# A change to a kernel

A Trainium2 kernel in raw Bass. Each change is traced through the code before it is run; then its result is given, and at the end why.

## The inputs

From the reference program:

~~~python
kernel_name = 'mk_hybrid_d1_jaxref_r8_e373a1'
~~~

The reference program's inputs, by name, type and shape:

~~~text
L0_attn_a_x: float32 [2, 1024, 128]
L0_attn_a_W_q: float32 [128, 1024]
L0_attn_a_W_k: float32 [128, 1024]
L0_attn_a_W_v: float32 [128, 1024]
L0_attn_a_content_bias: float32 [16, 64]
L0_attn_a_relative_bias: float32 [16, 64]
L0_attn_a_W_rel: float32 [64, 64]
L0_attn_a_b_rel: float32 [64]
L0_attn_a_W_o: float32 [1024, 128]
L0_attn_a_b_o: float32 [128]
L0_attn_b_w_qkv: float32 [128, 384]
L0_attn_b_b_qkv: float32 [384]
L0_attn_b_w_out: float32 [128, 128]
L0_attn_b_b_out: float32 [128]
L0_ffn_W_r: float32 [128, 128]
L0_ffn_W_k: float32 [128, 128]
L0_ffn_W_v: float32 [128, 128]
L0_ffn_mu_r: float32 [128]
L0_ffn_mu_k: float32 [128]
~~~

## The kernel

This version passes the check below. Parts that the changes do not touch are left out, as marked.

~~~python
from contextlib import ExitStack
import numpy as np
import concourse.bass as bass
from concourse import mybir
P = 128
E = 128
NB, NT = 2, 1024
BLK = NT // P
H, D = 16, 64
NP_ = H // 2
CH = 512
CB = CH // P
NC = NB * NT // CH
HALVES = NT // CH
HALO = 16
SUB = 32
WIN = SUB + 2 * HALO
NW = CH // SUB
CK = CH + 2 * HALO
KH = CK // 2
SIDE = WIN
EDGE = HALO + SIDE
XC = CK + 2 * SIDE
NX = NW + 2
HB, DB = 16, 8
PARTS = 3
KROWS = PARTS * PARTS * DB
EPS = 1e-5
INF = 10000.0
SCALE = 1.0 / float(np.sqrt(np.float32(H * D)))
ALU = mybir.AluOpType
ACT = mybir.ActivationFunctionType
AX = mybir.AxisListType
# ... lines 34 to 44 left out
        for blk in range(CB):
# ... lines 46 to 60 left out
def layouts(i):
# ... lines 62 to 67 left out
    return {
# ... lines 69 to 75 left out
        "brel": np.tile(a["L0_attn_a_b_rel"], 2)[:, None],
# ... lines 77 to 82 left out
class NormSems:
    def __init__(self, sem, name):
        (self.st, self.mv, self.lnv, self.rstd, self.xh, self.t_ps, self.t_ev) = (
            sem(f"{name}_{n}") for n in ("st", "mv", "lnv", "rstd", "xh", "t_ps", "t_ev"))
class FfnSet:
    def __init__(self, sem, name, bank, xh, out, mix, prev, k, e, s, stats):
        self.bank, self.xh, self.out, self.mix, self.prev, self.k, self.e, self.s = bank, xh, out, mix, prev, k, e, s
        self.stat, self.mv, self.lnv, self.rstd = stats
        self.ln = NormSems(sem, name)
        (self.s_prev, self.s_mix, self.s_r_ps, self.s_k_ps, self.s_relu, self.s_sq, self.s_exp, self.s_one, self.s_sig,
         self.s_v_ps, self.s_gate, self.s_out) = (
            sem(f"{name}_{n}") for n in "prev mix r_ps k_ps relu sq exp one sig v_ps gate out".split())
def program(nc, ins, out_dram, split_dram, rq_dram):
    ctx = ExitStack()
    with ctx:
        def sb(name, shape, dt=F32):
            return ctx.enter_context(nc.sbuf_tensor(name, shape, dt))
        def sem(name):
            return ctx.enter_context(nc.semaphore(name))
        ps = ctx.enter_context(nc.psum_tensor("ps", [P, 8, 512], F32))
        x_tok = sb("x_tok", [P, NB * BLK, E])
        ident = sb("ident", [P, P])
# ... lines 105 to 113 left out
        wr_t = sb("wr_t_sb", [P, E])
        wk_t = sb("wk_t_sb", [P, E])
        wv2_t = sb("wv2_t_sb", [P, E])
# ... lines 117 to 160 left out
        x1 = sb("x1", [P, CB, E])
        xh = sb("xh", [P, CB, E])
        fx = sb("fx", [P, NB, NT + 1])
        x_mid = x_tok
        second = lambda lo, hi: arena[:, 12288 + lo * CH:12288 + hi * CH]
        pair_of = lambda v: v.rearrange("p (a t) -> p a t", a=2)
        blocks_of = lambda v: v.rearrange("p (k e) -> p k e", e=E)
        F = [FfnSet(sem, "f0", 5, xh[:], x1[:], sb("fmix", [P, 2, CH])[:], sb("fprev", [P, 2, CH])[:],
                    sb("fk", [P, CH])[:], sb("fe", [P, CH])[:], sb("fs", [P, CH])[:], (stat, mv, lnv, rstd)),
             FfnSet(sem, "f1", 1, blocks_of(second(0, 1)), blocks_of(second(1, 2)), pair_of(second(2, 4)),
                    pair_of(second(4, 6)), xT[:, 0, 0:CH], second(6, 7), second(7, 8),
                    (stat[:, CB:], mv[:, CB:], lnv[:, CB:], rstd[:, CB:]))]
        x3t = arena[:, 12288:12800]
# ... lines 174 to 193 left out
        lnb = NormSems(sem, "b")
        ln_end = [NormSems(sem, f"end{b}") for b in range(NB)]
        f_exp, f_relu, f_gate = F[0].s_exp, F[0].s_relu, F[0].s_gate
# ... lines 197 to 201 left out
        (wf_done, den_act, ln_done, r_act, r_free, item_ps, item_done, b_bias) = map(sem, names)
        out_stored = [sem(f"out_stored{k}") for k in range(NB)]
        stack_in, rqx_in, z_ev, g_done = ([sem(f"{n}{s}") for s in range(2)]
                                                  for n in ("stack_in", "rqx_in", "z_ev", "g_done"))
# ... lines 206 to 217 left out
        def zh_view(v, par):
            return zh[:, par::2, 2 * v * SUB:(2 * v + 2) * SUB].rearrange("p g (w t) -> p w g t", w=2)
        def ln_stats(d, f, q, n, src):
            d.memset(idle[:, 0:1], 0.0)
            for blk in range(CB):
                ins_ = d.bn_stats(f.stat[:, blk, :], src(blk))
            ins_.then_inc(q.st, 1)
            d.wait_ge(q.st, n + 1)
            d.memset(idle[:, 1:2], 0.0)
            for blk in range(CB):
                ins_ = d.bn_aggr(f.mv[:, blk, :], f.stat[:, blk, :])
            ins_.then_inc(q.mv, 1)
        def ln_apply(d, f, q, n, src):
            d.wait_ge(q.mv, n + 1)
            d.wait_ge(q.rstd, n + 1)
            for blk in range(CB):
                ins_ = d.tensor_scalar(f.xh[:, blk, :], src(blk), f.mv[:, blk, 0:1], f.rstd[:, blk:blk + 1], ALU.subtract, ALU.mult)
            ins_.then_inc(q.xh, 1)
        def ln_act(a, f, q, n):
            a.wait_ge(q.mv, n + 1)
            a.activation(f.lnv[:, 0:CB], f.mv[:, 0:CB, 1], ACT.Ln, bias=eps[:, 0:1]).then_inc(q.lnv, 1)
            a.wait_ge(q.lnv, n + 1)
            a.activation(f.rstd[:, 0:CB], f.lnv[:, 0:CB], ACT.Exp, scale=-0.5).then_inc(q.rstd, 1)
        def fx_at(b, hf, back=0):
            return fx[:, bass.ds(b, 1), bass.ds(hf * CH + 1 - back, CH)].rearrange("p a t -> p (a t)")
        def ffn_turn(t, f, n):
            t.wait_ge(f.ln.xh, n + 1)
            t.wait_ge(f.s_exp, n + START)
            for blk in range(CB):
                mm = t.transpose(ps[:, f.bank, blk * P:(blk + 1) * P], f.xh[:, blk, :], ident[:])
            mm.then_inc(f.ln.t_ps, 1)
        def ffn_key_gate(t, f, n):
            t.wait_ge(f.s_mix, n * 2 + 2)
            t.wait_ge(f.s_relu, n + START)
            t.matmul(ps[:, f.bank + 1, :], wk_t[:], f.mix[:, 1, :], start=True, stop=True).then_inc(f.s_k_ps, 1)
            t.wait_ge(f.ln.t_ev, n + 1)
            for blk in range(CB):
                mm = t.matmul(ps[:, f.bank, blk * P:(blk + 1) * P], f.mix[:, 0, blk * P:(blk + 1) * P], wr_t[:], start=True, stop=True)
            mm.then_inc(f.s_r_ps, 1)
        def ffn_value(t, f, n):
            t.wait_ge(f.s_sq, n + 1)
            t.wait_ge(f.s_gate, n + START)
            for blk in range(CB):
                mm = t.matmul(ps[:, f.bank + 2, blk * P:(blk + 1) * P], f.k[:, blk * P:(blk + 1) * P], wv2_t[:], start=True, stop=True)
            mm.then_inc(f.s_v_ps, 1)
        def ffn_turned(a, f, n, b, hf):
            a.wait_ge(f.ln.t_ps, n + 1)
            a.copy(fx_at(b, hf), ps[:, f.bank, :]).then_inc(f.ln.t_ev, 1)
        def relu_square(a, f, n):
            a.wait_ge(f.s_k_ps, n + 1)
            a.wait_ge(f.s_v_ps, n + START)
            a.activation(f.k, ps[:, f.bank + 1, :], ACT.Relu).then_inc(f.s_relu, 1)
            a.wait_ge(f.s_relu, n + 1 + START)
            a.activation(f.k, f.k, ACT.Square).then_inc(f.s_sq, 1)
        def ffn_act(a, f, n):
            relu_square(a, f, n)
            a.wait_ge(f.s_r_ps, n + 1)
            a.wait_ge(f.s_one, n + START)
            a.activation(f.e, ps[:, f.bank, :], ACT.Exp, scale=-1.0).then_inc(f.s_exp, 1)
        def ffn_mix(d, f, n, b, hf):
            d.wait_ge(f.ln.t_ev, n + 1)
            for k in (1, 0):
                d.tensor_scalar(f.prev[:, k, :], fx_at(b, hf, 1), mu_rest[:, k:k + 1], None, ALU.mult).then_inc(f.s_prev, 1)
            for m, k in enumerate((1, 0)):
                d.wait_ge(f.s_prev, n * 2 + m + 1)
                d.scalar_tensor_tensor(f.mix[:, k, :], fx_at(b, hf), mu[:, k:k + 1], f.prev[:, k, :], ALU.mult, ALU.add).then_inc(f.s_mix, 1)
        def ffn_sigmoid(d, f, n):
            d.wait_ge(f.s_exp, n + 1 + START)
            d.tensor_scalar(f.s, f.e, 1.0, None, ALU.add).then_inc(f.s_one, 1)
            d.wait_ge(f.s_one, n + 1 + START)
            d.reciprocal(f.s, f.s).then_inc(f.s_sig, 1)
        def ffn_gate(d, f, n, res, dst):
            d.wait_ge(f.s_sig, n + 1)
            d.wait_ge(f.s_v_ps, n + 1 + START)
            d.tensor_tensor(f.s, ps[:, f.bank + 2, :], f.s, ALU.mult).then_inc(f.s_gate, 1)
            d.wait_ge(f.s_gate, n + 1 + START)
            d.tensor_tensor(dst, f.s.rearrange("p (k e) -> p k e", e=E), res, ALU.add).then_inc(f.s_out, 1)
        QUARTERS = [(F[1 - b], hf + (NC if b == 1 else 0), b, hf) for b in range(NB) for hf in range(HALVES)]
        def in_order(text, **parts):
            for word in text.split():
                parts[word[:-1]](*QUARTERS[int(word[-1])])
        def end_stats(d, b):
            d.memset(idle[:, 0:1], 0.0)
            for blk in range(b * BLK, (b + 1) * BLK):
                ins_ = d.bn_stats(stat[:, blk, :], x_mid[:, blk, :])
            ins_.then_inc(ln_end[b].st, 1)
            d.wait_ge(ln_end[b].st, 1)
            for blk in range(b * BLK, (b + 1) * BLK):
                ins_ = d.bn_aggr(mv[:, blk, :], stat[:, blk, :])
            ins_.then_inc(ln_end[b].mv, 1)
# ... lines 308 to 313 left out
        WU_BANKS, WVO_BANKS = (6, 7, 0, 1), (2, 3, 6, 7)
        START, START_DMA = 1, 16
        RF = 5
        first = {
            "sp": (parts_stored, rq_stored, *out_stored),
            "pool": (rot_done, norm_done, b_rot, g_done[0], g_done[1]),
            "pe": (s_ps, pt_ps, pv_ps, y_ps, k_ps, b_qk_t, *(f.s_v_ps for f in F)),
            "act": (q_ev, k_ev, pt_ev, b_rqt, b_hi, b_exp, b_mid, exp_done, *(f.s_exp for f in F), *(f.s_relu for f in F)),
            "dve": (u_ev, x1_done, s_masked, b_qkv, b_elu, b_r1, b_lo, *(f.s_gate for f in F), *(f.s_one for f in F)),
# ... lines 323 to 328 left out
        NI = NB * NP_ // 2
        ACT_LIST = [0, 1, 2, 4, 5, 6, 8, 9, 10, 12, 13, 15, 14]
        NA = len(ACT_LIST)
        ITEMS = [("U", 0), ("U", 1), ("U", 2), ("U", 3), ("O", 0), ("U", 4), ("U", 5), ("O", 1), ("U", 6)]
        PER = len(ITEMS)
        def turn_no(i, s):
            return 2 * i + s
        def items_of(it):
            if isinstance(it, int) and it == 0:
                return [x for x in ITEMS if x[0] == "U"], 0
            return ITEMS, it * PER - 2
        def before(i, s):
            return (i, 0) if s else (i - 1, 1)
        def if_any(eng, s, n):
            if not isinstance(n, int) or n > 0:
                eng.wait_ge(s, n)
# ... lines 345 to 362 left out
        def behind(eng, s, per, c):
            if not isinstance(c, int):
                eng.wait_ge(s, (c - 1) * per + START)
# ... lines 366 to 520 left out
        def _(pe):
# ... lines 522 to 557 left out
            def pe_chunk(c, back):
# ... lines 559 to 586 left out
                def turn_probs(p):
                    t.wait_ge(norm_done, c * NP_ + p + 1 + START)
                    t.wait_ge(pt_ev, c * NP_ + p + START)
                    for blk in range(CB):
                        mm = t.transpose(ps[:, 7, blk * P:(blk + 1) * P], pr[:, p % 2, blk].rearrange("p h w -> p (h w)"), ident[:])
                    mm.then_inc(pt_ps, 1)
                def values_out(blk):
                    t.wait_ge(ze_ev, c * 8 + 2 * blk + 2)
                    t.wait_ge(zo_ev, c * 8 + 2 * blk + 2)
                    dst = ps[:, 4, blk * P:(blk + 1) * P]
                    for h in range(H):
                        t.matmul(dst, zh[:, h, blk * P:(blk + 1) * P], wvo[:, h, :], start=(h == 0), stop=False)
                    mm = t.matmul(dst, ones[:], bo[:], start=False, stop=True)
                    if blk == CB - 1:
                        mm.then_inc(y_ps, 1)
# ... lines 602 to 605 left out
                    for k in range(4 * k5, min(4 * k5 + 4, NX)):
                        mm = t.transpose(ps[:, bank, (k % 4) * P:(k % 4 + 1) * P], xc[:, k * SUB:k * SUB + P], ident[:])
                    mm.then_inc(xw_ps, 1)
                steps = pe_background(c - 1) if back else [nothing] * (NW // 2 + 2)
                t.wait_ge(xc_ready, c + 1)
                proj(0)
                behind(t, b_rqt, 1, c)
# ... lines 613 to 625 left out
                    if p >= 2:
                        turn_probs(p - 2)
                    scores(p)
                turn_probs(NP_ - 2)
                turn_probs(NP_ - 1)
                t.wait_ge(s_masked, c * NP_ + NP_ + START)
                t.wait_ge(pt_ev, c * NP_ + NP_ + START)
                t.wait_ge(q_ev, c * NP_ + NP_ + START)
                t.wait_ge(u_ev, c * NP_ + NP_ + START)
                t.wait_ge(k_ev, c * NP_ + NP_ + START)
                for v in range(NW // 2):
                    if v >= 2:
                        t.wait_ge(ze_ev, c * 8 + v - 1)
# ... lines 639 to 644 left out
                                          xw[rows, w + 2 * (1 - par), :], pt[rows, :, w * SUB:(w + 1) * SUB], start=True, stop=True)
                            if w2:
                                mm.then_inc(pv_ps, 1)
                    if v < NW // 2 - 1:
                        steps[v + 1]()
                    if v % 2 and v > 1:
                        values_out(v // 2 - 1)
                steps[NW // 2]()
                values_out(CB - 1)
                steps[NW // 2 + 1]()
            def pe_background(n):
                def turn_out():
                    t.wait_ge(b_rqt, n + START)
                    t.wait_ge(b_hi, 2 * n + START)
                    t.wait_ge(b_r1, 2 * n + START)
                    ffn_turn(t, F[0], n)
                def turn_mid():
                    t.wait_ge(lnb.xh, n + 1)
                    t.wait_ge(f_exp, n + 1 + START)
                    for blk in range(CB):
                        mm = t.transpose(ps[:, 5, blk * P:(blk + 1) * P], xh[:, blk, :], ident[:])
                    mm.then_inc(lnb.t_ps, 1)
                def project(side):
                    t.wait_ge((lnb.t_ev, f_relu, f_gate)[side], n + 1 + (START if side else 0))
                    for blk in range(CB):
                        mm = t.matmul(ps[:, 5 + side, blk * P:(blk + 1) * P], x3t[:, blk * P:(blk + 1) * P],
                                      wqkv[:, side * E:(side + 1) * E], start=True, stop=True)
                    mm.then_inc(b_qkv_ps, 1)
                def projections():
                    for side in range(3):
                        project(side)
                def turn_qk():
                    t.wait_ge(b_elu, n + 1 + START)
                    t.wait_ge(b_qkv, n * 3 + 3 + START)
                    for side in range(2):
                        for blk in range(CB):
                            mm = t.transpose(ps[:, 6 + side, blk * P:(blk + 1) * P], qkv[:, side, blk], ident[:])
                        mm.then_inc(b_qk_t, 1)
                def turn_rotated():
                    t.wait_ge(b_rot, n * 2 + 1 + START)
                    for blk in range(CB):
                        mm = t.transpose(ps[:, 5, blk * P:(blk + 1) * P], rq[:, blk, :], ident[:])
                    mm.then_inc(b_rq_t, 1)
                return [nothing, turn_out, lambda: ffn_key_gate(t, F[0], n), lambda: ffn_value(t, F[0], n), nothing,
                        turn_mid, projections, nothing, turn_qk, turn_rotated]
            def den(s, gi, ih, bank):
                h, jb = gi % 2, gi // 2
                return t.matmul(ps[:, bank, :], ks[0:KROWS, s, h, jb * P:(jb + 1) * P],
                                qs[0:KROWS, s, h, ih * 512:(ih + 1) * 512], start=True, stop=True)
            def den_a(i, s, n):
                no = turn_no(i, s) * NA + n
                bank = 2 * ((s * NA + n) % 2)
# ... lines 697 to 712 left out
            def item(i, s, k):
                items, base = items_of(turn_no(i, s))
                kind, j = items[k]
                bank = 4 + (s + k) % 2
                if_any(t, item_done, base + k - 1)
                if kind == "U":
                    mm = den(s, 4 * (j // 2) + 3, j % 2, bank)
                else:
                    mm = output(*before(i, s), j, bank)
                mm.then_inc(item_ps, 1)
            def z(i, s, jb, ih):
                it, m = turn_no(i, s), jb // 2
                t.wait_ge(r_act, it * NA + 3 * m + (2 if jb % 2 == 0 else 3 if m < 3 else 4))
                if jb % 2:
                    lst, base = items_of(it)
                    t.wait_ge(item_done, base + lst.index(("U", 2 * m + ih if m < 3 else 6)) + 1)
                for h in range(2):
                    mm = t.matmul(ps[D * h:D * (h + 1), 6 + ih, :], wf[:, s, h, jb].rearrange("p a d -> p (a d)"),
                                  r_buf[:, 4 * (m % 2) + 2 * (jb % 2) + h, ih * 512:(ih + 1) * 512],
                                  start=(jb == 0), stop=(jb == BLK - 1))
                return mm
            ORDER = ["u a a z z u a z z", "u u a a z z u a z z", "u a a z z u a z z a", "u a a z z u a z z"]
            def next_turn(i, s):
                return (i, 1) if s == 0 else (i + 1, 0)
            def turn_pe(i, s):
                it = turn_no(i, s)
                more = s == 0 or not isinstance(i, int) or i < NI - 1
                lst, _ = items_of(it)
                ahead_a = [(i, s, n) for n in range(3, NA)] + ([(*next_turn(i, s), n) for n in range(3)] if more else [])
                ahead_u = [(i, s, k) for k in range(2, len(lst))] + ([(*next_turn(i, s), k) for k in range(2)] if more else [])
                done, waited = 0, False
                for m in range(4):
                    for x in ORDER[m].split():
                        if x in ("a", "u"):
                            if not {"a": ahead_a, "u": ahead_u}[x]:
                                continue
                            which = {"a": ahead_a, "u": ahead_u}[x].pop(0)
                            if which[1] != s and not waited:
                                t.wait_ge(stack_in[which[1]], (which[0] + 1) * 192)
                                waited = True
                            {"a": den_a, "u": item}[x](*which)
                        elif x == "z":
                            if done == 0:
                                t.wait_ge(wf_done, it + 1)
                                pi, ps_ = before(i, s)
                                if_any(t, z_ev[ps_], pi + 1)
                            mm = z(i, s, done // 2, done % 2)
                            done += 1
                            if done % 4 == 0:
                                mm.then_inc(r_free, 1)
            def ahead():
                t.wait_ge(stack_in[0], 192)
                t.wait_ge(x1_done, NC + START)
                item(0, 0, 0)
                for n in range(3):
                    den_a(0, 0, n)
            chunks(t, pe_chunk, pe_background, ahead)
            t.wait_ge(b_rqt, NC + START)
            item(0, 0, 1)
            t.wait_ge(b_r1, 2 * NC + START)
            turns(t, turn_pe)
            parts_pe = dict(turn=lambda f, n, b, hf: ffn_turn(t, f, n), key=lambda f, n, b, hf: ffn_key_gate(t, f, n),
# ... lines 775 to 785 left out
        def _(act):
# ... lines 787 to 805 left out
            def act_chunk(c, back):
                def evac_proj(p):
                    a.wait_ge(q_ps, c * NP_ + p + 1)
                    a.wait_ge(s_ps, c * NP_ + max(p - 1, 0) + START)
                    a.activation(qt[0:D, p % 2, 0, :], ps[0:D, 0, :], ACT.Identity, bias=cb_pair[0:D, p:p + 1])
                    a.activation(qt[D:P, p % 2, 1, :], ps[D:P, 0, :], ACT.Identity, bias=cb_pair[D:P, p:p + 1]).then_inc(q_ev, 1)
                    a.wait_ge(k_ps, c * NP_ + p + 1 + START)
                    for par in range(2):
                        rows = slice(D * par, D * par + D)
                        ins_ = a.activation(kt[rows, p % 2, par, :].rearrange("p (a t) -> p a t", a=2), ps[rows, 3:5, 0:KH],
                                            ACT.Identity, bias=brel[rows, 0:1])
                    ins_.then_inc(k_ev, 1)
                def exp_s(p):
                    a.wait_ge(sub_done, c * NP_ + p + 1)
                    a.wait_ge(pt_ps, c * NP_ + max(p - 1, 0) + START)
                    a.activation(pr[:, p % 2], sm[:, p % 2], ACT.Exp, scale=SCALE).then_inc(exp_done, 1)
                def evac_probs(p):
                    a.wait_ge(pt_ps, c * NP_ + p + 1 + START)
                    a.copy(pt[:, p, :], ps[:, 7, :]).then_inc(pt_ev, 1)
                def evac_windows(k5):
                    a.wait_ge(xw_ps, c * 5 + k5 + 1)
                    if k5 == 0:
                        a.wait_ge(pv_ps, c * 16 + START)
                    n = min(4, NX - 4 * k5)
                    a.copy(xw[:, 4 * k5:4 * k5 + n, :], ps[:, 5 + k5 % 3, 0:n * E].rearrange("p (w e) -> p w e", w=n)).then_inc(xw_ev, 1)
                steps = act_background(c - 1) if back else [nothing] * (NW // 2 + 2)
                evac_proj(0)
                for k5 in range(3):
                    evac_windows(k5)
# ... lines 835 to 838 left out
                behind(a, b_qk_t, 2, c)
                behind(a, b_r1, 2, c)
                for p in range(NP_ + 1):
                    if p >= 1:
                        exp_s(p - 1)
                    if p > 0 and p + 1 < NP_:
                        evac_proj(p + 1)
                    if p >= 2:
                        evac_probs(p - 2)
                evac_probs(NP_ - 1)
                steps[0]()
                for v in range(NW // 2):
                    a.wait_ge(pv_ps, c * 16 + 2 * v + 1 + START)
                    a.wait_ge(y_ps, c + START)
                    a.copy(zh_view(v, 0), ps[:, 2 * (v % 2), :].rearrange("p (w g t) -> p w g t", w=2, g=NP_)).then_inc(ze_ev, 1)
                    steps[v + 1]()
                steps[NW // 2 + 1]()
            def act_background(n):
                b, hf = n // HALVES, n % HALVES
                def turned():
                    a.wait_ge(lnb.t_ps, n + 1)
                    a.copy(x3t, ps[:, 5, :]).then_inc(lnb.t_ev, 1)
                def exp_neg():
                    for side in range(2):
                        a.wait_ge(b_min, n * 2 + side + 1)
                        a.activation(qk_neg[:, side], qk_neg[:, side], ACT.Exp).then_inc(b_exp, 1)
                def split():
                    a.wait_ge(parts_stored, n * 32 + START_DMA)
                    for side in range(2):
                        a.wait_ge(b_qk_t, n * 2 + side + 1 + START)
                        a.copy(parts[:, side, 0, :], ps[:, 6 + side, :]).then_inc(b_hi, 1)
                    for side in range(2):
                        a.wait_ge(b_r1, n * 2 + side + 1 + START)
                        a.copy(parts[:, side, 1, :], rest[:, side, :]).then_inc(b_mid, 1)
                def rotated():
                    a.wait_ge(b_rq_t, n + 1)
                    a.copy(rqt, ps[:, 5, :]).then_inc(b_rqt, 1)
                def first():
                    a.wait_ge(rq_stored, n * 16 + START_DMA)
                    ffn_act(a, F[0], n)
                return [lambda: ln_act(a, F[0], F[0].ln, n), lambda: ffn_turned(a, F[0], n, b, hf), first, nothing,
                        lambda: ln_act(a, F[0], lnb, n), turned, exp_neg, nothing, split, rotated]
            def parts_of(s, n):
                k = (s * NA + n) % 2
                gi = ACT_LIST[n]
                r = r_buf[:, gi % 8, :]
                if gi == 15:
                    return ps[:, 2 * k, :], r[:, 512:1024]
                return ps[:, 2 * k:2 * k + 2, :].rearrange("p a t -> p (a t)"), r
            def log(i, s, n):
                no = turn_no(i, s) * NA + n
                src, dst = parts_of(s, n)
                a.wait_ge(den_act, no + 1)
                a.wait_ge(r_free, turn_no(i, s) * 4 + ACT_LIST[n] // 4 - 1 + RF)
                a.activation(dst, src, ACT.Ln).then_inc(ln_done, 1)
            def inv(i, s, n):
# ... lines 895 to 912 left out
            def ahead():
                log(0, 0, 0)
                for n in range(2):
                    log(0, 0, n + 1)
                    inv(0, 0, n)
# ... lines 918 to 921 left out
            def gate(f, n, b, hf):
                a.wait_ge(f.s_r_ps, n + 1)
                a.wait_ge(f.s_gate, n + START)
                a.activation(f.e, ps[:, f.bank, :], ACT.Sigmoid).then_inc(f.s_exp, 1)
            parts_act = dict(turned=lambda f, n, b, hf: ffn_turned(a, f, n, b, hf),
                             square=lambda f, n, b, hf: relu_square(a, f, n), gate=gate)
            in_order("turned0 square0", **parts_act)
            end_rstd(a, 1)
            a.wait_ge(rq_stored, NC * 16 + START_DMA)
            in_order("gate0 turned1 turned2 square1 gate1 square2 gate2 turned3 square3 gate3", **parts_act)
        @block.vector
        def _(dve):
# ... lines 934 to 967 left out
            def dve_chunk(c, back):
# ... lines 969 to 975 left out
                def mask_max(p):
                    d.wait_ge(s_ps, c * NP_ + p + 1 + START)
                    d.wait_ge(exp_done, c * NP_ + max(p - 1, 0) + START)
                    src = ps[:, 5 + p % 2, :].rearrange("p (k h w) -> p k h w", h=2, w=WIN)
                    for par in range(2):
                        ins_ = d.scalar_tensor_tensor(sm[:, p % 2, :, par, :], src[:, :, par, :], head_const[:, 2 * p + par:2 * p + par + 1],
                                                      mask[:, bass.ds(hf, 1)].rearrange("p a k w -> p (a k) w"), ALU.add, ALU.add)
                    ins_.then_inc(s_masked, 1)
                    d.wait_ge(s_masked, c * NP_ + p + 1 + START)
                    d.tensor_reduce(mx[:, p % 2, :], sm[:, p % 2].rearrange("p k h w -> p (k h) w"), AX.X, ALU.max).then_inc(mx_done, 1)
                def total(p):
                    d.wait_ge(exp_done, c * NP_ + p + 1 + START)
                    d.tensor_reduce(tot[:, p % 2, :], pr[:, p % 2].rearrange("p k h w -> p (k h) w"), AX.X, ALU.add).then_inc(sum_done, 1)
                    d.wait_ge(sum_done, c * NP_ + p + 1)
                    d.wait_ge(norm_done, c * NP_ + max(p - 1, 0) + START)
                    d.reciprocal(rtot[:, p % 2, :], tot[:, p % 2, :]).then_inc(rec_done, 1)
                steps = dve_background(c - 1) if back else [nothing] * (NW // 2 + 2)
                d.wait_ge(k_ps, c * NP_ + START)
                if back:
                    d.wait_ge(xw_ps, c * 5)
                d.tensor_copy(xc[:], xT[:, bass.ds(b, 1), bass.ds(hf * CH, XC)].rearrange("p a t -> p (a t)")).then_inc(xc_ready, 1)
                behind(d, b_exp, 2, c)
                behind(d, b_elu, 1, c)
# ... lines 999 to 1006 left out
                        total(p - 1)
                    if p < NP_:
                        mask_max(p)
                steps[0]()
                for v in range(NW // 2):
                    d.wait_ge(pv_ps, c * 16 + 2 * v + 2 + START)
                    d.wait_ge(y_ps, c + START)
                    d.tensor_copy(zh_view(v, 1), ps[:, 2 * (v % 2) + 1, :].rearrange("p (w g t) -> p w g t", w=2, g=NP_)).then_inc(zo_ev, 1)
                    steps[v + 1]()
                d.wait_ge(y_ps, c + 1 + START)
                d.tensor_tensor(x1[:], ps[:, 4, :].rearrange("p (k e) -> p k e", e=E), x_tok[:, bass.ds(c * CB, CB), :],
                                ALU.add).then_inc(x1_done, 1)
            def dve_background(n):
                b, hf = n // HALVES, n % HALVES
                x_c = x_mid[:, bass.ds(n * CB, CB), :]
                mid = lambda k: x_mid[:, bass.ds(n * CB + k, 1), :].rearrange("p a e -> p (a e)")
                bias = lambda side: bqkv[:, side * E:(side + 1) * E].unsqueeze(1).broadcast_to([P, CB, E])
                def norm_in():
                    d.wait_ge(x1_done, n + 1 + START)
                    ln_stats(d, F[0], F[0].ln, n, lambda k: x1[:, k, :])
                    ln_apply(d, F[0], F[0].ln, n, lambda k: x1[:, k, :])
                def mix():
                    d.wait_ge(b_rot, 2 * n + START)
                    ffn_mix(d, F[0], n, b, hf)
                def gate_norm():
                    ffn_gate(d, F[0], n, x1[:], x_c)
                    d.wait_ge(F[0].s_out, n + 1)
                    ln_stats(d, F[0], lnb, n, mid)
                    ln_apply(d, F[0], lnb, n, mid)
                    d.wait_ge(lnb.xh, n + 1)
                    d.tensor_tensor(x_c, x_c, bout[:].unsqueeze(1).broadcast_to([P, CB, E]), ALU.add).then_inc(b_bias, 1)
                def add_bias():
                    for side in range(3):
                        dst = qkv[:, side] if side < 2 else v_tok[:, bass.ds(n * CB, CB), :]
                        d.wait_ge(b_qkv_ps, n * 3 + side + 1)
                        d.tensor_tensor(dst, ps[:, 5 + side, :].rearrange("p (k e) -> p k e", e=E), bias(side), ALU.add).then_inc(b_qkv, 1)
                        if side < 2:
                            d.wait_ge(b_qkv, n * 3 + side + 1 + START)
                            d.tensor_scalar(qk_neg[:, side], qkv[:, side].rearrange("p k n -> p (k n)"), 0.0, None, ALU.min).then_inc(b_min, 1)
                def elu_one():
                    d.wait_ge(b_exp, n * 2 + 2 + START)
                    flat = qkv[:].rearrange("p a k n -> p (a k n)")
                    d.scalar_tensor_tensor(flat, flat, 0.0, qk_neg[:].rearrange("p a t -> p (a t)"), ALU.max, ALU.add).then_inc(b_elu, 1)
                def split():
                    for side in range(2):
                        d.wait_ge(b_hi, n * 2 + side + 1 + START)
                        d.tensor_tensor(rest[:, side, :], ps[:, 6 + side, :], parts[:, side, 0, :], ALU.subtract).then_inc(b_r1, 1)
                    for side in range(2):
                        d.wait_ge(b_mid, n * 2 + side + 1 + START)
                        d.wait_ge(b_r1, n * 2 + side + 1 + START)
                        d.tensor_tensor(parts[:, side, 2, :], rest[:, side, :], parts[:, side, 1, :], ALU.subtract).then_inc(b_lo, 1)
                return [norm_in, mix, nothing, lambda: ffn_sigmoid(d, F[0], n), gate_norm,
                        nothing, add_bias, elu_one, split, nothing]
            def take(i, s, k):
                it = turn_no(i, s)
                lst, base = items_of(it)
                kind, j = lst[k]
                bank = 4 + (s + k) % 2
                if kind == "U":
                    m = j // 2
                    d.wait_ge(r_free, it * 4 + m - 1 + RF)
                    d.wait_ge(item_ps, base + k + 1)
                    d.reciprocal(r_buf[:, (4 * m + 3) % 8, (j % 2) * 512:(j % 2 + 1) * 512], ps[:, bank, :]).then_inc(item_done, 1)
                else:
                    b = turn_no(*before(i, s)) // NP_
# ... lines 1072 to 1081 left out
            def norm(f, n, b, hf):
# ... lines 1083 to 1086 left out
                for blk in range(CB):
                    at = b * BLK + hf * CB + blk
                    ins_ = d.tensor_scalar(f.xh[:, blk, :], x_mid[:, at, :], mv[:, at, 0:1], rstd[:, at:at + 1], ALU.subtract, ALU.mult)
                ins_.then_inc(f.ln.xh, 1)
            def mix(f, n, b, hf):
                if hf:
                    d.wait_ge(f.s_r_ps, n)
                ffn_mix(d, f, n, b, hf)
            def gate(f, n, b, hf):
                d.wait_ge(f.s_exp, n + 1 + START)
                d.wait_ge(f.s_v_ps, n + 1 + START)
                if hf:
                    d.wait_ge(f.s_out, n)
                d.tensor_tensor(f.s, ps[:, f.bank + 2, :], f.e, ALU.mult).then_inc(f.s_gate, 1)
            total = NB * NP_ * PER - 2
            end_stats(d, 0)
            in_order("norm0 mix0", norm=norm, mix=mix)
# ... lines 1104 to 1113 left out
def kernel(**inputs):
# ... lines 1115 to 1120 left out
    ins = {k: nc.dram_tensor(f"in_{k}", v.shape, mybir.dt.from_np(v.dtype), kind="ExternalInput").ap() for k, v in arrays.items()}
    out = nc.dram_tensor("out", [NB * NT // CH, P, CB, E], F32, kind="ExternalOutput").ap()
    split = nc.dram_tensor("split_parts", [2, NB, PARTS, P, NT], BF16, kind="Internal").ap()
    rq = nc.dram_tensor("rotated_q", [NB, P, NT], F32, kind="Internal").ap()
# ... lines 1125 to 1129 left out
~~~

## The check

Each version is built for the chip and then run in the instruction-level simulator with its race detector on. The run must end, and the outputs must be finite and agree with the reference within bounds. A version can fail by a data race, a semaphore race, a deadlock, NaN or inf, wrong values, a read of memory that it has not written, or a refusal by the build. The simulator fills memory that was never written with NaN and refuses most reads of bytes that still belong to an earlier tile.

## Change 1, to the kernel above

~~~diff
--- before.py
+++ after.py
@@ -85,8 +85,9 @@
         (self.st, self.mv, self.lnv, self.rstd, self.xh, self.t_ps, self.t_ev) = (
             sem(f"{name}_{n}") for n in ("st", "mv", "lnv", "rstd", "xh", "t_ps", "t_ev"))
 class FfnSet:
-    def __init__(self, sem, name, bank, xh, out, mix, prev, k, e, s, stats):
-        self.bank, self.xh, self.out, self.mix, self.prev, self.k, self.e, self.s = bank, xh, out, mix, prev, k, e, s
+    def __init__(self, sem, name, banks, xh, out, mix, prev, k, e, s, stats):
+        self.gate_bank, self.key_bank, self.value_bank = banks
+        self.xh, self.out, self.mix, self.prev, self.k, self.e, self.s = xh, out, mix, prev, k, e, s
         self.stat, self.mv, self.lnv, self.rstd = stats
         self.ln = NormSems(sem, name)
         (self.s_prev, self.s_mix, self.s_r_ps, self.s_k_ps, self.s_relu, self.s_sq, self.s_exp, self.s_one, self.s_sig,
@@ -165,9 +166,9 @@
         second = lambda lo, hi: arena[:, 12288 + lo * CH:12288 + hi * CH]
         pair_of = lambda v: v.rearrange("p (a t) -> p a t", a=2)
         blocks_of = lambda v: v.rearrange("p (k e) -> p k e", e=E)
-        F = [FfnSet(sem, "f0", 5, xh[:], x1[:], sb("fmix", [P, 2, CH])[:], sb("fprev", [P, 2, CH])[:],
+        F = [FfnSet(sem, "f0", (0, 1, 4), xh[:], x1[:], sb("fmix", [P, 2, CH])[:], sb("fprev", [P, 2, CH])[:],
                     sb("fk", [P, CH])[:], sb("fe", [P, CH])[:], sb("fs", [P, CH])[:], (stat, mv, lnv, rstd)),
-             FfnSet(sem, "f1", 1, blocks_of(second(0, 1)), blocks_of(second(1, 2)), pair_of(second(2, 4)),
+             FfnSet(sem, "f1", (2, 3, 5), blocks_of(second(0, 1)), blocks_of(second(1, 2)), pair_of(second(2, 4)),
                     pair_of(second(4, 6)), xT[:, 0, 0:CH], second(6, 7), second(7, 8),
                     (stat[:, CB:], mv[:, CB:], lnv[:, CB:], rstd[:, CB:]))]
         x3t = arena[:, 12288:12800]
@@ -244,36 +245,36 @@
             t.wait_ge(f.ln.xh, n + 1)
             t.wait_ge(f.s_exp, n + START)
             for blk in range(CB):
-                mm = t.transpose(ps[:, f.bank, blk * P:(blk + 1) * P], f.xh[:, blk, :], ident[:])
+                mm = t.transpose(ps[:, f.gate_bank, blk * P:(blk + 1) * P], f.xh[:, blk, :], ident[:])
             mm.then_inc(f.ln.t_ps, 1)
         def ffn_key_gate(t, f, n):
             t.wait_ge(f.s_mix, n * 2 + 2)
             t.wait_ge(f.s_relu, n + START)
-            t.matmul(ps[:, f.bank + 1, :], wk_t[:], f.mix[:, 1, :], start=True, stop=True).then_inc(f.s_k_ps, 1)
+            t.matmul(ps[:, f.key_bank, :], wk_t[:], f.mix[:, 1, :], start=True, stop=True).then_inc(f.s_k_ps, 1)
             t.wait_ge(f.ln.t_ev, n + 1)
             for blk in range(CB):
-                mm = t.matmul(ps[:, f.bank, blk * P:(blk + 1) * P], f.mix[:, 0, blk * P:(blk + 1) * P], wr_t[:], start=True, stop=True)
+                mm = t.matmul(ps[:, f.gate_bank, blk * P:(blk + 1) * P], f.mix[:, 0, blk * P:(blk + 1) * P], wr_t[:], start=True, stop=True)
             mm.then_inc(f.s_r_ps, 1)
         def ffn_value(t, f, n):
             t.wait_ge(f.s_sq, n + 1)
             t.wait_ge(f.s_gate, n + START)
             for blk in range(CB):
-                mm = t.matmul(ps[:, f.bank + 2, blk * P:(blk + 1) * P], f.k[:, blk * P:(blk + 1) * P], wv2_t[:], start=True, stop=True)
+                mm = t.matmul(ps[:, f.value_bank, blk * P:(blk + 1) * P], f.k[:, blk * P:(blk + 1) * P], wv2_t[:], start=True, stop=True)
             mm.then_inc(f.s_v_ps, 1)
         def ffn_turned(a, f, n, b, hf):
             a.wait_ge(f.ln.t_ps, n + 1)
-            a.copy(fx_at(b, hf), ps[:, f.bank, :]).then_inc(f.ln.t_ev, 1)
+            a.copy(fx_at(b, hf), ps[:, f.gate_bank, :]).then_inc(f.ln.t_ev, 1)
         def relu_square(a, f, n):
             a.wait_ge(f.s_k_ps, n + 1)
             a.wait_ge(f.s_v_ps, n + START)
-            a.activation(f.k, ps[:, f.bank + 1, :], ACT.Relu).then_inc(f.s_relu, 1)
+            a.activation(f.k, ps[:, f.key_bank, :], ACT.Relu).then_inc(f.s_relu, 1)
             a.wait_ge(f.s_relu, n + 1 + START)
             a.activation(f.k, f.k, ACT.Square).then_inc(f.s_sq, 1)
         def ffn_act(a, f, n):
             relu_square(a, f, n)
             a.wait_ge(f.s_r_ps, n + 1)
             a.wait_ge(f.s_one, n + START)
-            a.activation(f.e, ps[:, f.bank, :], ACT.Exp, scale=-1.0).then_inc(f.s_exp, 1)
+            a.activation(f.e, ps[:, f.gate_bank, :], ACT.Exp, scale=-1.0).then_inc(f.s_exp, 1)
         def ffn_mix(d, f, n, b, hf):
             d.wait_ge(f.ln.t_ev, n + 1)
             for k in (1, 0):
@@ -289,7 +290,7 @@
         def ffn_gate(d, f, n, res, dst):
             d.wait_ge(f.s_sig, n + 1)
             d.wait_ge(f.s_v_ps, n + 1 + START)
-            d.tensor_tensor(f.s, ps[:, f.bank + 2, :], f.s, ALU.mult).then_inc(f.s_gate, 1)
+            d.tensor_tensor(f.s, ps[:, f.value_bank, :], f.s, ALU.mult).then_inc(f.s_gate, 1)
             d.wait_ge(f.s_gate, n + 1 + START)
             d.tensor_tensor(dst, f.s.rearrange("p (k e) -> p k e", e=E), res, ALU.add).then_inc(f.s_out, 1)
         QUARTERS = [(F[1 - b], hf + (NC if b == 1 else 0), b, hf) for b in range(NB) for hf in range(HALVES)]
@@ -606,7 +607,8 @@
                     for k in range(4 * k5, min(4 * k5 + 4, NX)):
                         mm = t.transpose(ps[:, bank, (k % 4) * P:(k % 4 + 1) * P], xc[:, k * SUB:k * SUB + P], ident[:])
                     mm.then_inc(xw_ps, 1)
-                steps = pe_background(c - 1) if back else [nothing] * (NW // 2 + 2)
+                turn_in, key_gate, value, turn_mid, projections, turn_qk, turn_rotated = (
+                    pe_background(c - 1) if back else [nothing] * 7)
                 t.wait_ge(xc_ready, c + 1)
                 proj(0)
                 behind(t, b_rqt, 1, c)
@@ -626,13 +628,19 @@
                     if p >= 2:
                         turn_probs(p - 2)
                     scores(p)
+                t.wait_ge(q_ev, c * NP_ + NP_ + START)
+                t.wait_ge(u_ev, c * NP_ + NP_ + START)
+                t.wait_ge(k_ev, c * NP_ + NP_ + START)
+                turn_in()
+                key_gate()
                 turn_probs(NP_ - 2)
+                value()
                 turn_probs(NP_ - 1)
                 t.wait_ge(s_masked, c * NP_ + NP_ + START)
                 t.wait_ge(pt_ev, c * NP_ + NP_ + START)
-                t.wait_ge(q_ev, c * NP_ + NP_ + START)
-                t.wait_ge(u_ev, c * NP_ + NP_ + START)
-                t.wait_ge(k_ev, c * NP_ + NP_ + START)
+                if back:
+                    t.wait_ge(f_exp, c + START)
+                    t.wait_ge(f_relu, c + START)
                 for v in range(NW // 2):
                     if v >= 2:
                         t.wait_ge(ze_ev, c * 8 + v - 1)
@@ -645,27 +653,32 @@
                                           xw[rows, w + 2 * (1 - par), :], pt[rows, :, w * SUB:(w + 1) * SUB], start=True, stop=True)
                             if w2:
                                 mm.then_inc(pv_ps, 1)
-                    if v < NW // 2 - 1:
-                        steps[v + 1]()
+                    if v == 2:
+                        turn_mid()
+                        if back:
+                            t.wait_ge(f_gate, c + START)
                     if v % 2 and v > 1:
                         values_out(v // 2 - 1)
-                steps[NW // 2]()
+                    if v == 3:
+                        projections()
+                    if v == 6:
+                        turn_qk()
+                turn_rotated()
                 values_out(CB - 1)
-                steps[NW // 2 + 1]()
             def pe_background(n):
-                def turn_out():
+                def turn_mid():
                     t.wait_ge(b_rqt, n + START)
                     t.wait_ge(b_hi, 2 * n + START)
                     t.wait_ge(b_r1, 2 * n + START)
-                    ffn_turn(t, F[0], n)
-                def turn_mid():
                     t.wait_ge(lnb.xh, n + 1)
-                    t.wait_ge(f_exp, n + 1 + START)
                     for blk in range(CB):
                         mm = t.transpose(ps[:, 5, blk * P:(blk + 1) * P], xh[:, blk, :], ident[:])
                     mm.then_inc(lnb.t_ps, 1)
+                def value():
+                    t.wait_ge(x1_done, n + 1 + START)
+                    ffn_value(t, F[0], n)
                 def project(side):
-                    t.wait_ge((lnb.t_ev, f_relu, f_gate)[side], n + 1 + (START if side else 0))
+                    t.wait_ge(lnb.t_ev, n + 1)
                     for blk in range(CB):
                         mm = t.matmul(ps[:, 5 + side, blk * P:(blk + 1) * P], x3t[:, blk * P:(blk + 1) * P],
                                       wqkv[:, side * E:(side + 1) * E], start=True, stop=True)
@@ -685,8 +698,8 @@
                     for blk in range(CB):
                         mm = t.transpose(ps[:, 5, blk * P:(blk + 1) * P], rq[:, blk, :], ident[:])
                     mm.then_inc(b_rq_t, 1)
-                return [nothing, turn_out, lambda: ffn_key_gate(t, F[0], n), lambda: ffn_value(t, F[0], n), nothing,
-                        turn_mid, projections, nothing, turn_qk, turn_rotated]
+                return [lambda: ffn_turn(t, F[0], n), lambda: ffn_key_gate(t, F[0], n), value, turn_mid, projections,
+                        turn_qk, turn_rotated]
             def den(s, gi, ih, bank):
                 h, jb = gi % 2, gi // 2
                 return t.matmul(ps[:, bank, :], ks[0:KROWS, s, h, jb * P:(jb + 1) * P],
@@ -731,7 +744,7 @@
                                   r_buf[:, 4 * (m % 2) + 2 * (jb % 2) + h, ih * 512:(ih + 1) * 512],
                                   start=(jb == 0), stop=(jb == BLK - 1))
                 return mm
-            ORDER = ["u a a z z u a z z", "u u a a z z u a z z", "u a a z z u a z z a", "u a a z z u a z z"]
+            ORDER = "u a a z u z a z z u u a a z u z a z z u a a z u z a z z a u a a z u z a z z"
             def next_turn(i, s):
                 return (i, 1) if s == 0 else (i + 1, 0)
             def turn_pe(i, s):
@@ -741,28 +754,29 @@
                 ahead_a = [(i, s, n) for n in range(3, NA)] + ([(*next_turn(i, s), n) for n in range(3)] if more else [])
                 ahead_u = [(i, s, k) for k in range(2, len(lst))] + ([(*next_turn(i, s), k) for k in range(2)] if more else [])
                 done, waited = 0, False
-                for m in range(4):
-                    for x in ORDER[m].split():
-                        if x in ("a", "u"):
-                            if not {"a": ahead_a, "u": ahead_u}[x]:
-                                continue
-                            which = {"a": ahead_a, "u": ahead_u}[x].pop(0)
-                            if which[1] != s and not waited:
-                                t.wait_ge(stack_in[which[1]], (which[0] + 1) * 192)
-                                waited = True
-                            {"a": den_a, "u": item}[x](*which)
-                        elif x == "z":
-                            if done == 0:
-                                t.wait_ge(wf_done, it + 1)
-                                pi, ps_ = before(i, s)
-                                if_any(t, z_ev[ps_], pi + 1)
-                            mm = z(i, s, done // 2, done % 2)
-                            done += 1
-                            if done % 4 == 0:
-                                mm.then_inc(r_free, 1)
+                for x in ORDER.split():
+                    if x == "z":
+                        if done == 0:
+                            t.wait_ge(wf_done, it + 1)
+                            pi, ps_ = before(i, s)
+                            if_any(t, z_ev[ps_], pi + 1)
+                        mm = z(i, s, done // 2, done % 2)
+                        done += 1
+                        if done % 4 == 0:
+                            mm.then_inc(r_free, 1)
+                        continue
+                    todo, issue = (ahead_a, den_a) if x == "a" else (ahead_u, item)
+                    if todo:
+                        which = todo.pop(0)
+                        if which[1] != s and not waited:
+                            t.wait_ge(stack_in[which[1]], (which[0] + 1) * 192)
+                            waited = True
+                        issue(*which)
             def ahead():
                 t.wait_ge(stack_in[0], 192)
-                t.wait_ge(x1_done, NC + START)
+                t.wait_ge(f_exp, NC + START)
+                t.wait_ge(f_relu, NC + START)
+                t.wait_ge(f_gate, NC + START)
                 item(0, 0, 0)
                 for n in range(3):
                     den_a(0, 0, n)
@@ -828,7 +842,8 @@
                         a.wait_ge(pv_ps, c * 16 + START)
                     n = min(4, NX - 4 * k5)
                     a.copy(xw[:, 4 * k5:4 * k5 + n, :], ps[:, 5 + k5 % 3, 0:n * E].rearrange("p (w e) -> p w e", w=n)).then_inc(xw_ev, 1)
-                steps = act_background(c - 1) if back else [nothing] * (NW // 2 + 2)
+                ln_first, turned, key_gate, ln_mid, turned_mid, exp_neg, split, rotated = (
+                    act_background(c - 1) if back else [nothing] * 8)
                 evac_proj(0)
                 for k5 in range(3):
                     evac_windows(k5)
@@ -839,20 +854,31 @@
                 behind(a, b_qk_t, 2, c)
                 behind(a, b_r1, 2, c)
                 for p in range(NP_ + 1):
+                    if p == NP_:
+                        turned()
                     if p >= 1:
                         exp_s(p - 1)
                     if p > 0 and p + 1 < NP_:
                         evac_proj(p + 1)
+                    if p == 3:
+                        ln_first()
+                    if p == NP_:
+                        key_gate()
                     if p >= 2:
                         evac_probs(p - 2)
                 evac_probs(NP_ - 1)
-                steps[0]()
                 for v in range(NW // 2):
                     a.wait_ge(pv_ps, c * 16 + 2 * v + 1 + START)
                     a.wait_ge(y_ps, c + START)
                     a.copy(zh_view(v, 0), ps[:, 2 * (v % 2), :].rearrange("p (w g t) -> p w g t", w=2, g=NP_)).then_inc(ze_ev, 1)
-                    steps[v + 1]()
-                steps[NW // 2 + 1]()
+                    if v == 1:
+                        ln_mid()
+                    if v == 2:
+                        turned_mid()
+                    if v == 4:
+                        exp_neg()
+                split()
+                rotated()
             def act_background(n):
                 b, hf = n // HALVES, n % HALVES
                 def turned():
@@ -876,8 +902,8 @@
                 def first():
                     a.wait_ge(rq_stored, n * 16 + START_DMA)
                     ffn_act(a, F[0], n)
-                return [lambda: ln_act(a, F[0], F[0].ln, n), lambda: ffn_turned(a, F[0], n, b, hf), first, nothing,
-                        lambda: ln_act(a, F[0], lnb, n), turned, exp_neg, nothing, split, rotated]
+                return [lambda: ln_act(a, F[0], F[0].ln, n), lambda: ffn_turned(a, F[0], n, b, hf), first,
+                        lambda: ln_act(a, F[0], lnb, n), turned, exp_neg, split, rotated]
             def parts_of(s, n):
                 k = (s * NA + n) % 2
                 gi = ACT_LIST[n]
@@ -922,7 +948,7 @@
             def gate(f, n, b, hf):
                 a.wait_ge(f.s_r_ps, n + 1)
                 a.wait_ge(f.s_gate, n + START)
-                a.activation(f.e, ps[:, f.bank, :], ACT.Sigmoid).then_inc(f.s_exp, 1)
+                a.activation(f.e, ps[:, f.gate_bank, :], ACT.Sigmoid).then_inc(f.s_exp, 1)
             parts_act = dict(turned=lambda f, n, b, hf: ffn_turned(a, f, n, b, hf),
                              square=lambda f, n, b, hf: relu_square(a, f, n), gate=gate)
             in_order("turned0 square0", **parts_act)
@@ -989,7 +1015,8 @@
                     d.wait_ge(sum_done, c * NP_ + p + 1)
                     d.wait_ge(norm_done, c * NP_ + max(p - 1, 0) + START)
                     d.reciprocal(rtot[:, p % 2, :], tot[:, p % 2, :]).then_inc(rec_done, 1)
-                steps = dve_background(c - 1) if back else [nothing] * (NW // 2 + 2)
+                norm_stats, norm_in, mix, sigmoid, gate, norm_mid, add_bias, elu_one, split, _ = (
+                    dve_background(c - 1) if back else [nothing] * 10)
                 d.wait_ge(k_ps, c * NP_ + START)
                 if back:
                     d.wait_ge(xw_ps, c * 5)
@@ -1007,12 +1034,20 @@
                         total(p - 1)
                     if p < NP_:
                         mask_max(p)
-                steps[0]()
+                    if p == 2:
+                        norm_stats()
+                    if p == 4:
+                        norm_in()
+                    if p == NP_ - 1:
+                        mix()
+                sigmoid()
                 for v in range(NW // 2):
                     d.wait_ge(pv_ps, c * 16 + 2 * v + 2 + START)
                     d.wait_ge(y_ps, c + START)
                     d.tensor_copy(zh_view(v, 1), ps[:, 2 * (v % 2) + 1, :].rearrange("p (w g t) -> p w g t", w=2, g=NP_)).then_inc(zo_ev, 1)
-                    steps[v + 1]()
+                    if v in (0, 1, 4, 5):
+                        {0: gate, 1: norm_mid, 4: add_bias, 5: elu_one}[v]()
+                split()
                 d.wait_ge(y_ps, c + 1 + START)
                 d.tensor_tensor(x1[:], ps[:, 4, :].rearrange("p (k e) -> p k e", e=E), x_tok[:, bass.ds(c * CB, CB), :],
                                 ALU.add).then_inc(x1_done, 1)
@@ -1021,17 +1056,19 @@
                 x_c = x_mid[:, bass.ds(n * CB, CB), :]
                 mid = lambda k: x_mid[:, bass.ds(n * CB + k, 1), :].rearrange("p a e -> p (a e)")
                 bias = lambda side: bqkv[:, side * E:(side + 1) * E].unsqueeze(1).broadcast_to([P, CB, E])
-                def norm_in():
+                def norm_stats():
                     d.wait_ge(x1_done, n + 1 + START)
                     ln_stats(d, F[0], F[0].ln, n, lambda k: x1[:, k, :])
+                def norm_in():
                     ln_apply(d, F[0], F[0].ln, n, lambda k: x1[:, k, :])
                 def mix():
                     d.wait_ge(b_rot, 2 * n + START)
                     ffn_mix(d, F[0], n, b, hf)
-                def gate_norm():
+                def gate():
                     ffn_gate(d, F[0], n, x1[:], x_c)
                     d.wait_ge(F[0].s_out, n + 1)
                     ln_stats(d, F[0], lnb, n, mid)
+                def norm_mid():
                     ln_apply(d, F[0], lnb, n, mid)
                     d.wait_ge(lnb.xh, n + 1)
                     d.tensor_tensor(x_c, x_c, bout[:].unsqueeze(1).broadcast_to([P, CB, E]), ALU.add).then_inc(b_bias, 1)
@@ -1055,8 +1092,8 @@
                         d.wait_ge(b_mid, n * 2 + side + 1 + START)
                         d.wait_ge(b_r1, n * 2 + side + 1 + START)
                         d.tensor_tensor(parts[:, side, 2, :], rest[:, side, :], parts[:, side, 1, :], ALU.subtract).then_inc(b_lo, 1)
-                return [norm_in, mix, nothing, lambda: ffn_sigmoid(d, F[0], n), gate_norm,
-                        nothing, add_bias, elu_one, split, nothing]
+                return [norm_stats, norm_in, mix, lambda: ffn_sigmoid(d, F[0], n), gate, norm_mid, add_bias, elu_one, split,
+                        nothing]
             def take(i, s, k):
                 it = turn_no(i, s)
                 lst, base = items_of(it)
@@ -1097,7 +1134,7 @@
                 d.wait_ge(f.s_v_ps, n + 1 + START)
                 if hf:
                     d.wait_ge(f.s_out, n)
-                d.tensor_tensor(f.s, ps[:, f.bank + 2, :], f.e, ALU.mult).then_inc(f.s_gate, 1)
+                d.tensor_tensor(f.s, ps[:, f.value_bank, :], f.e, ALU.mult).then_inc(f.s_gate, 1)
             total = NB * NP_ * PER - 2
             end_stats(d, 0)
             in_order("norm0 mix0", norm=norm, mix=mix)
~~~

### Trace

1. The diff, in order.
- `FfnSet` takes three banks. F[0] moves from 5/6/7 to 0/1/4, F[1] from 1/2/3 to 2/3/5, and every FFN helper follows.
- `pe_chunk` issues `turn_in`, `key_gate` and `value` around the last `turn_probs`. `q_ev`, `u_ev`, `k_ev` move up; `f_exp`, `f_relu`, `f_gate` waits are new.
- `pe_background`: the `b_rqt`, `b_hi`, `b_r1` waits move to `turn_mid`, `value` gains `x1_done`, `project` waits only for `lnb.t_ev`, and the list shrinks to 7.
- `ORDER` is flattened, with one `u` a `z` earlier in each group. `ahead` exchanges `x1_done` for three FFN counters.
- ACT and DVE steps are respread, with lists of 8 and 10.

2. Banks 0 and 1 in chunk c, n = c-1. `evac_proj` reads bank 0, and zh evacuation uses 0 to 3. Can `turn_in` overwrite a live q? No: all eight `q_ev`, `u_ev` and `k_ev` are awaited first. Conversely, v=0 may not overwrite the gate or key result. `t.wait_ge(f_exp, c + START)` equals n+1+START, after the Exp reads bank 0; `f_relu` likewise covers bank 1. The gate matmul replaces the transpose only after `f.ln.t_ev`.

3. Bank 4 holds k in `ps[rows, 3:5]`, y, and now value. `k_ev` closes k, and `x1_done >= n+1+START` closes the previous y read. `values_out(0)` first writes bank 4 at v=3. PE waits for `f_gate >= c + START` at v=2, after DVE's product. That order holds.

4. Is there a cycle at the end of the scores, say c=1, n=0? DVE p=2 does the stats after `mask_max(2)`. ACT p=3 does `evac_proj(4)`, then `ln_first`, which needs only those stats. DVE p=4 then applies the norm. PE reaches `scores(7)`, then `turn_in`. ACT at p=8 runs `turned` before `exp_s(7)`; its preceding `evac_probs(5)` was fed before `scores(7)`. DVE `mix` at p=7 then gets `t_ev`, and PE gets two `s_mix`. ACT `exp_s(7)` needs `mask_max(7)`, issued before `mix`, and six turned pairs, already issued. ACT `key_gate` needs only the PE key and gate matmuls. PE `turn_probs(6)` needs `total(6)`, before `mix`. `value` needs `s_sq`, which does not need `turn_probs(7)`. No cycle appears.

5. The v loop. DVE v=0 `gate` supplies `lnb.mv`, ACT v=1 makes rstd, DVE v=1 writes `xh`, and PE v=2 transposes it. ACT v=2 copies `x3t`, and PE v=3 projects. DVE v=4 adds the bias, ACT v=4 takes `b_min`, DVE v=5 takes `b_exp`, and PE v=6 takes `b_elu`. Each producer needs only windows PE has already issued: ze(4) is what PE v=6 demands, and it precedes `exp_neg`. No wait points forward.

6. `project` lost its waits on sides 1 and 2. Do banks 6 and 7 still hold something? FFN no longer uses them. Scores in 6 close with `s_masked`, probabilities in 7 with `pt_ev`, and the previous split with `b_hi` and `b_r1` in `turn_mid`. `turn_qk` waits for all three `b_qkv`.

7. SBUF reuse. `xh` is rewritten by `norm_mid` only after `s_v_ps`, which follows `turn_in` and its copy. `x1` is overwritten at the end of the chunk, after `gate` used it. `fmix` was read by the previous matmuls, and DVE has since met `s_exp`. `fk` waits for `s_v_ps`, `fe` for `s_one`. The Trainium skill's VectorE page warns that a same-engine read-after-write needs a semaphore; `s_out` and `s_one` waits remain. Hidden aliases of other temporaries cannot be checked.

8. `turn_rotated` now precedes `values_out(CB - 1)`. It needs `b_rot`, fed after `b_elu` of DVE v=5; DVE's own wait for y comes after `split`. The pool lines are left out, but no printed line makes rotation wait for y.

9. Tail. `ahead` needs `f_gate >= NC + START`, value 5, from n=3. It would hang if PE called it before `value` of the tail. `chunks` is left out. The last list entries are `turn_rotated`, `rotated` and a retained DVE `nothing`, which suits a call just before the last step; this stays unproved. After that wait banks 0, 1 and 4 are free, and 2 and 3 were closed by `ze_ev` and `zo_ev` in `values_out`. Bank 5 is taken by `item(0, 0, 1)` only after `b_rqt`.

10. `ORDER` per turn: 16 `z`, 13 `a`, 9 `u`, unchanged. The moved `u` in group 0 is k=3, needing `item_done` through k=1. In group 1 it is k=6, needing O0 taken; in group 2, k=8, needing U5, whose take requires only group 0 freed. In group 3 it is the next k=1, needing U6, whose take requires group 1 freed. On turn 0, with seven items, the next k=1 falls in group 2 and needs U6; group 1 has already incremented `r_free`. None needs the displaced `z`.

11. End phase. The last dens used banks 2 and 3; the last odd `z` waits for all 13 `r_act`, so PE may reuse them for quarter 0. F[1]'s value bank is now 5, an item bank. Are the final outputs read from bank 5 before `value0` writes? The PE order and final takes are left out, so this is open; no printed line shows a collision. F[0] follows in quarters 2 and 3, after batch 1's statistics, and its banks are disjoint from F[1]'s.

12. Weighing: every printed reuse is closed. The riskiest new access is `values_out(0)` on bank 4 after the FFN value, closed by `t.wait_ge(f_gate, c + START)`. The residual risks are bank 5 at the end (a race) and the placement of `ahead` (a hang). The forecast is that the check will pass.

Verdict before the run: it passes the check (chance of passing: 69 in 100).

### Result

The version passed the check.

## Why change 1 passed

A near version deadlocked:

~~~text
DeadlockException: Deadlock detected!
simulate(): machine quiescent with 12 timeline(s) still parked — deadlock:
  Core 0: PE waits for DVE, DVE waits for PE.
  The program has branches, so an instruction said to be still to come may never run.
  Core 0: PE is stuck at I-2167 (Matmult, kernel.py:705): item_done (Sem225) is 3 and must be >= 8. DVE I-4062 (Reciprocal, kernel.py:1107) would add 1, but DVE is stuck at it; 50 more instructions would add to it.
  Core 0: DVE is stuck at I-4062 (Reciprocal, kernel.py:1107): item_ps (Sem224) is 3 and must be >= 4. PE I-2167 (Matmult, kernel.py:705) would add 1, but PE is stuck at it; 6 more instructions would add to it.
[cut]
~~~

From that version to this one:

~~~diff
--- before.py
+++ after.py
@@ -755,23 +755,22 @@
                 ahead_u = [(i, s, k) for k in range(2, len(lst))] + ([(*next_turn(i, s), k) for k in range(2)] if more else [])
                 done, waited = 0, False
-                for m in range(4):
-                    for x in ORDER[m].split():
-                        if x in ("a", "u"):
-                            if not {"a": ahead_a, "u": ahead_u}[x]:
-                                continue
-                            which = {"a": ahead_a, "u": ahead_u}[x].pop(0)
-                            if which[1] != s and not waited:
-                                t.wait_ge(stack_in[which[1]], (which[0] + 1) * 192)
-                                waited = True
-                            {"a": den_a, "u": item}[x](*which)
-                        elif x == "z":
-                            if done == 0:
-                                t.wait_ge(wf_done, it + 1)
-                                pi, ps_ = before(i, s)
-                                if_any(t, z_ev[ps_], pi + 1)
-                            mm = z(i, s, done // 2, done % 2)
-                            done += 1
-                            if done % 4 == 0:
-                                mm.then_inc(r_free, 1)
+                for x in ORDER.split():
+                    if x == "z":
+                        if done == 0:
+                            t.wait_ge(wf_done, it + 1)
+                            pi, ps_ = before(i, s)
+                            if_any(t, z_ev[ps_], pi + 1)
+                        mm = z(i, s, done // 2, done % 2)
+                        done += 1
+                        if done % 4 == 0:
+                            mm.then_inc(r_free, 1)
+                        continue
+                    todo, issue = (ahead_a, den_a) if x == "a" else (ahead_u, item)
+                    if todo:
+                        which = todo.pop(0)
+                        if which[1] != s and not waited:
+                            t.wait_ge(stack_in[which[1]], (which[0] + 1) * 192)
+                            waited = True
+                        issue(*which)
             def ahead():
                 t.wait_ge(stack_in[0], 192)
~~~

The change turns `ORDER` from a list of four strings into one string, so the loop that consumes it must change too. Here `for x in ORDER.split()` yields all 38 words: 16 `z`, 13 `a`, 9 `u`. That empties both look-ahead lists and places the fourth, eighth, twelfth and sixteenth `z`, which increment `r_free`.

The near version has the same flat string but `for m in range(4)` over `ORDER[m].split()`. By the code, `ORDER[0]` to `ORDER[3]` are the characters `u`, space, `a`, space. A turn then issues one item (k=2) and one den (n=3), and no `z`. Items 0 and 1 come before the turns, so turn 0 ends with `item_ps` 3. Turn 1 goes straight to its k=2: `base` is 9 - 2 = 7 and `base + k - 1` is 8, the value at which PE I-2167 is stuck with `item_done` 3. DVE I-4062 wants `base + k + 1` = 4, item k=3 of turn 0, which PE skipped. The message names both sides; the turn and item numbers are recomputed from the code.

The reordering is also sound. An item waits for the one two before it. The early ones need at most U6, whose take asks for `r_free` only through group 1.

The trace in hindsight. The forecast was right. Step 10 decided it: it recounted 16, 13 and 9 and followed each moved `u` to the item it needs. It took the whole string as consumed and did not quote `for x in ORDER.split()`, the line the near version lacks.



Step 9 left open the placement of `ahead`, and step 11 the reuse of bank 5 at the end; the pass settles both for the simulator. Step 8 rested on left-out pool lines, step 9 on `chunks`, and step 7 on hidden aliases. The chip was not run.

To carry over. When a schedule table changes from a list of strings to one string, check that every loop over it changes too, since an index still works but yields single characters; then recount the issued items against the semaphore targets of both engines.
